# A change to a kernel

A Trainium2 kernel in raw Bass. Each change is traced through the code before it is run; then its result is given, and at the end why.

## The inputs

The reference program's inputs, by name, type and shape:

~~~text
x: float32 [6250, 256]
src: int32 [206250]
dst: int32 [206250]
L0_gnn_W: float32 [256, 256]
L0_gnn_b: float32 [256]
L0_gnn_mag_w: float32 [1, 256]
L0_gnn_mag_b: float32 [1]
L0_gnn_attn_w: float32 [1, 512]
L0_mix_Wq: float32 [4, 256, 256]
L0_mix_Wk: float32 [4, 256, 256]
L0_mix_Wv: float32 [4, 256, 256]
L0_mix_Wo: float32 [4, 256, 256]
L0_mix_bo: float32 [4, 256]
L0_mix_ln1_g: float32 [4, 256]
L0_mix_ln1_b: float32 [4, 256]
L0_mix_W1: float32 [4, 256, 1024]
L0_mix_b1: float32 [4, 1024]
L0_mix_W2: float32 [4, 1024, 256]
L0_mix_b2: float32 [4, 256]
L0_mix_ln2_g: float32 [4, 256]
L0_mix_ln2_b: float32 [4, 256]
L0_ffn_W_ih: float32 [1024, 256]
L0_ffn_W_hh: float32 [1024, 256]
L0_ffn_b_ih: float32 [1024]
L0_ffn_b_hh: float32 [1024]
L0_ffn_W_lin: float32 [2, 256]
L0_ffn_b_lin: float32 [2]
L0_ffn_fw_att: float32 [1, 256]
L0_ffn_bw_att: float32 [1, 256]
~~~

## The kernel

This version passes the check below. Parts that the changes do not touch are left out, as marked.

~~~python
from contextlib import ExitStack
import concourse.bass as bass
from concourse import mybir
from concourse.alu_op_type import AluOpType as ALU
ACT = mybir.ActivationFunctionType
AX = mybir.AxisListType
F32 = mybir.dt.float32
I32 = mybir.dt.int32
BF16 = mybir.dt.bfloat16
ds = bass.ds
N = 6250
D = 256
R = 125
NT = N // R
KC = D // 128
# ... lines 16 to 31 left out
GT = G4 // 128
# ... lines 33 to 37 left out
def steps(eng, step):
    step(0, 0, (0, 0, 0), first=True)
    with eng.Fori(0, NSTEP // NSLOT - 1) as i:
# ... lines 41 to 52 left out
def gps_kernel(nc, x, src, dst, gnn_w, gnn_b, mag_b, attn_w, wq, wk, wv, wo, bo, g1, b1n, w1, b1, w2, b2,
# ... lines 54 to 60 left out
    dst_pj = dst.rearrange("(p j) -> p j", j=EC)
    dst_sc = dst.rearrange("(a b) -> a b", b=SC)
    src_pj = src.rearrange("(p j) -> p j", j=EC)
    def bcast(ap, n):
        return ap.partition_broadcast(n)
    top = ExitStack()
    with top:
        def sem(name):
            return top.enter_context(nc.semaphore(name))
        def sb(ctx, name, shape, dt=F32):
            return ctx.enter_context(nc.sbuf_tensor(name, shape, dt))
        def ps(ctx, name, shape=(128, 512)):
            return ctx.enter_context(nc.psum_tensor(name, list(shape), F32))
        idn = sb(top, "idn", [128, 128])
        small = sb(top, "small", [128, 8])
        nid = sb(top, "nid", [R, NT])
        lastb = sb(top, "lastb", [R, R])
        endp, endi = sb(top, "endp", [R, NT]), sb(top, "endi", [R, NT], I32)
# ... lines 79 to 85 stand in the diff
        s_dve, s_act, s_pool = sem("s_dve"), sem("s_act"), sem("s_pool")
        s_eps = sem("s_eps")
        n_z, n_pt, n_zt = sem("n_z"), sem("n_pt"), sem("n_zt")
        s_var, s_sd = sem("s_var"), sem("s_sd")
        def row_stats(dve, rows, i):
            dve.bn_stats(bst[:, 0, :], rows).then_inc(s_dve, 1)
            dve.wait_ge(s_dve, 1)
            dve.sem_inc(s_dve, -1)
            dve.bn_aggr(agg[:, 0, :], bst[:, 0, :]).then_inc(s_dve, 1)
            dve.wait_ge(s_dve, 1)
            dve.sem_inc(s_dve, -1)
            dve.tensor_copy(mv[:, ds(i, 1), :], agg[:, 0:1, :]).then_inc(s_dve, 1)
            dve.wait_ge(s_dve, 1)
            dve.sem_inc(s_dve, -1)
        def rstd_act(act):
            act.wait_ge(s_var, 1)
            act.sem_inc(s_var, -1)
            act.activation(sd[:], mv[:, :, 1], ACT.Sqrt, bias=small[0:R, 0:1]).then_inc(s_sd, 1)
        def rstd_dve(dve):
            dve.nop().then_inc(s_var, 1)
            dve.wait_ge(s_sd, 1)
            dve.sem_inc(s_sd, -1)
            dve.reciprocal(rs[:], sd[:]).then_inc(s_dve, 1)
            dve.wait_ge(s_dve, 1)
            dve.sem_inc(s_dve, -1)
        def tile_of(buf, i, n=1):
            return buf[:, ds(i, n), :].rearrange("p a c -> p (a c)")
        with ExitStack() as mid:
            y = sb(mid, "y", [R, NT, D])
            with ExitStack() as ctx:
                wg = sb(ctx, "wg", [128, KC, D + 1])
                gb = sb(ctx, "gb", [R, D])
                asb = sb(ctx, "asb", [R, 2, D])
                magb = sb(ctx, "magb", [R, 1])
                z = sb(ctx, "z_g", [R, 2, D])
                zt = sb(ctx, "zt_g", [128, 2, KC, R])
                ss, mg, cf = sb(ctx, "ss", [R, NT]), sb(ctx, "mg", [R, NT]), sb(ctx, "cf", [R, NT])
                nrm = sb(ctx, "nrm", [R, NT])
                hrow = sb(ctx, "hrow", [R, 2, HW])
                junk = sb(ctx, "junk_g", [R, D])
                junk2 = sb(ctx, "junk2_g", [R, 2, D])
                pt = [ps(ctx, f"pt_g{b}") for b in range(2)]
                ph = [ps(ctx, f"ph_g{b}") for b in range(2)]
                g_ph, g_h, g_hf = (sem(f"g_{n}") for n in ("ph", "h", "hf"))
                g_ss, g_sig, g_row, g_st = sem("g_ss"), sem("g_sig"), sem("g_row"), [sem("g_st0"), sem("g_st1")]
                subd, lasti = sb(ctx, "subd", [R, SN], I32), sb(ctx, "lasti", [R, R], I32)
                cmp = sb(ctx, "cmp", [R, NT, R], BF16)
                pst, psti = sb(ctx, "pst", [R, NT]), sb(ctx, "psti", [R, NT], I32)
                sub, subc = sb(ctx, "sub", [R, NT, SN], I32), sb(ctx, "subc", [R, NT, SN], BF16)
                fin, finc = sb(ctx, "fin", [R, NT, SC], I32), sb(ctx, "finc", [R, NT, SC], BF16)
                g_sub, g_ids, g_idx, g_rows = sem("g_sub"), sem("g_ids"), sem("g_idx"), sem("g_rows")
                block = ctx.enter_context(nc.Block())
                @block.sync
                def _(sp):
                    loads = [(y[:], x.rearrange("(i p) c -> p i c", p=R)), (idn[:], ident),
                             (wg[:], gnn_w.rearrange("(k p) n -> p k n", p=128)), (gb[:], bcast(gnn_b, R)),
                             (asb[:, 0, :], bcast(attn_w[0, 0:D], R)), (asb[:, 1, :], bcast(attn_w[0, D:2 * D], R)),
                             (magb[:], bcast(mag_b, R))]
                    for to, frm in loads:
                        sp.dma_start(to, frm).then_inc(s_load, 16)
                    sp.wait_ge(s_load, 16 * len(loads))
                    sp.sem_inc(s_load, -(16 * len(loads)))
                    sp.nop().then_inc(g_hf, 1)
                    with sp.Fori(0, NT // 2) as i:
                        for b in range(2):
                            sp.wait_ge(g_row, 1)
                            sp.sem_inc(g_row, -1)
                            sp.dma_start(node_tab[ds(i * SR + b * R, R), :], hrow[:, b, :]).then_inc(g_st[b], 16)
                @block.gpsimd
                def _(pool):
                    pool.wait_ge(g_idx, 1)
                    for t in range(NT):
                        pool.indirect_dma_start(sub[:, t, :], None, sub_tab,
                                                bass.IndirectOffsetOnAxis(ap=psti[:, t:t + 1], axis=0)).then_inc(g_rows, 16)
                    pool.wait_ge(g_idx, 2)
                    for t in range(NT):
                        pool.indirect_dma_start(fin[:, t, :], None, dst_sc,
# ... lines 163 to 180 stand in the diff
                    with nc.allow_non_contiguous_dma(reason="the last edge of each stretch of 50"):
                        act.dma_start(subd[:], dst_pj.rearrange("p (a b) -> p a b", b=SC)[:, :, SC - 1]).then_inc(g_sub, 16)
                    act.wait_ge(g_sub, 16)
                    with nc.allow_non_contiguous_dma(reason="one integer per partition"):
                        act.dma_start(sub_tab, subd[:]).then_inc(g_sub, 16)
                        act.dma_start(last_tab, subd[:, SN - 1:SN]).then_inc(g_sub, 16)
                    act.wait_ge(g_sub, 48)
                    act.dma_start(lasti[:], bcast(last_tab.rearrange("p a -> (p a)"), R)).then_inc(g_ids, 16)
# ... lines 189 to 208 stand in the diff
                        a.then_inc(s_dve, 1)
                        dve.wait_ge(s_dve, 1)
                        dve.sem_inc(s_dve, -1)
                    dve.memset(small[:, 0:1], EPS).then_inc(s_eps, 1)
                    dve.wait_ge(g_ids, 32)
                    then(dve.tensor_copy(lastb[:], lasti[:]))
                    then(dve.tensor_tensor(cmp[:], lastb[:].unsqueeze(1).broadcast_to([R, NT, R]), nid[:].unsqueeze(2).broadcast_to([R, NT, R]),
                                           ALU.is_le))
                    then(dve.tensor_reduce(pst[:], cmp[:], AX.X, ALU.add))
                    then(dve.tensor_scalar(pst[:], pst[:], float(R - 1), None, ALU.min))
# ... lines 219 to 226 stand in the diff
                    then(dve.tensor_tensor(subc[:], sub[:], nid[:].unsqueeze(2).broadcast_to([R, NT, SN]), ALU.is_le))
                    then(dve.tensor_reduce(endp[:], subc[:], AX.X, ALU.add))
# ... lines 229 to 246 stand in the diff
                    dve.sem_inc(g_sig, -1)
                    dve.tensor_scalar(nrm[:], nrm[:], 1e-12, None, ALU.max).then_inc(s_dve, 1)
                    dve.wait_ge(s_dve, 1)
                    dve.sem_inc(s_dve, -1)
# ... lines 251 to 269 stand in the diff
                                                     hrow[:, b, D + 1:D + 2]).then_inc(g_row, 1)
                    dve.wait_ge(g_rows, 32 * NT)
                    then(dve.tensor_tensor(finc[:], fin[:], nid[:].unsqueeze(2).broadcast_to([R, NT, SC]), ALU.is_le))
                    then(dve.tensor_reduce(endp[:], finc[:], AX.X, ALU.add))
                    then(dve.scalar_tensor_tensor(endp[:], pst[:], float(SC), endp[:], ALU.mult, ALU.add))
                    then(dve.tensor_scalar(endp[:], endp[:], 1.0, 0.0, ALU.subtract, ALU.max))
                    dve.tensor_copy(endi[:], endp[:])
                    for b in range(2):
                        dve.wait_ge(g_st[b], 16)
                        dve.sem_inc(g_st[b], -16)
            with ExitStack() as ctx:
                srci = sb(ctx, "srci", [R, EC], I32)
                dstf = sb(ctx, "dstf", [R, EC])
                pen = sb(ctx, "pen", [R, EC])
                eb = [sb(ctx, f"eb{s}", [R, UC, EW]) for s in range(NSLOT)]
                eidx = [sb(ctx, f"eidx{s}", [R, UC], I32) for s in range(NSLOT)]
                emax, eden = sb(ctx, "emax", [R, NSLOT, UC + 1]), sb(ctx, "eden", [R, NSLOT, UC])
                eab, exb = sb(ctx, "eab", [R, NSLOT, 2 * UC]), sb(ctx, "exb", [R, NSLOT, 2 * UC])
                ecar = sb(ctx, "ecar", [R, D])
                e_in, e_init = sem("e_in"), sem("e_init")
                e_got = [sem(f"e_got{s}") for s in range(NSLOT)]
# ... lines 291 to 294 left out
                def edge_gather(pool, place):
# ... lines 296 to 298 left out
                    pool.tensor_copy(eidx[s][:, 0:n], srci[:, ds(c0, n)]).then_inc(s_pool, 1)
# ... lines 300 to 304 left out
                def edge_max(dve, place):
# ... lines 306 to 312 left out
                    dve.tensor_tensor_scan(emax[:, s, f + 1:], pen[:, ds(c0, n)], eb[s][:, 0:n, D], emax[:, s, f:f + 1],
                                           ALU.add, ALU.max).then_inc(s_dve, 1)
                    dve.wait_ge(s_dve, 1)
                    dve.sem_inc(s_dve, -1)
                    dve.tensor_tensor(eab[:, s, 0:n], emax[:, s, f:UC], pen[:, ds(c0, n)], ALU.add).then_inc(s_dve, 1)
                    dve.wait_ge(s_dve, 1)
                    dve.sem_inc(s_dve, -1)
                    dve.tensor_tensor(eab[:, s, 0:n], eab[:, s, 0:n], emax[:, s, f + 1:], ALU.subtract).then_inc(s_dve, 1)
                    dve.wait_ge(s_dve, 1)
                    dve.sem_inc(s_dve, -1)
                    dve.tensor_tensor(eab[:, s, n:2 * n], eb[s][:, 0:n, D], emax[:, s, f + 1:], ALU.subtract).then_inc(e_ab, 1)
                def edge_weigh(act, place):
# ... lines 325 to 330 left out
                    for j in range(n):
                        a = act.activation(eb[s][:, j, 0:D], eb[s][:, j, 0:D], ACT.Copy, scale=exb[:, s, n + j:n + j + 1])
                    a.then_inc(e_bv, 1)
                def edge_sum(dve, place):
# ... lines 335 to 339 left out
                    dve.tensor_tensor_scan(eden[:, s, f:], exb[:, s, 0:n], exb[:, s, n:2 * n], eden[:, o, UC - 1:UC], ALU.mult, ALU.add).then_inc(s_dve, 1)
# ... lines 341 to 344 left out
                    dve.tensor_copy(eb[s][:, 0:n, D + 2], dstf[:, ds(c0, n)])
                    for j in range(n):
                        before = ecar[:] if j == 0 else eb[s][:, j - 1, 0:D]
                        dve.scalar_tensor_tensor(eb[s][:, j, 0:D], before, exb[:, s, j:j + 1], eb[s][:, j, 0:D], ALU.mult, ALU.add).then_inc(s_dve, 1)
# ... lines 349 to 351 left out
                def edge_store(sp, place):
# ... lines 353 to 355 left out
                    sp.dma_start(edge_pj[:, ds(c0, n), :], eb[s][:, 0:n, :]).then_inc(e_free[s], 16)
                def units(eng, layer, which, do):
                    with eng.Fori(0, NSTEP // NSLOT) as i:
# ... lines 359 to 385 left out
                kn, kt_, za, zt = (sb(ctx, n, [128, KC]) for n in ("kn", "kt", "za", "zt_m"))
# ... lines 387 to 410 left out
                def bias_dve(dve, s, bias):
                    dve.tensor_tensor(tile_of(y, s * 2, 2), tile_of(y, s * 2, 2), flat(bias[:]), ALU.add).then_inc(s_dve, 1)
                    dve.wait_ge(s_dve, 1)
                    dve.sem_inc(s_dve, -1)
                def norm_dve(dve, s):
                    dve.wait_ge(m_zf, 1)
                    dve.sem_inc(m_zf, -1)
                    for j in range(2):
                        a = dve.tensor_scalar(z[:, j, :], tile_of(y, s * 2 + j), mv[:, ds(s * 2 + j, 1), 0], rs[:, ds(s * 2 + j, 1)],
                                              ALU.subtract, ALU.mult)
                    a.then_inc(m_z, 1)
                def norm_pe(pe):
                    pe.wait_ge(m_z, 1)
                    pe.sem_inc(m_z, -1)
                    for j in range(2):
                        for k in range(KC):
                            t = pe.transpose(p_t[:, k * SR + j * R:k * SR + j * R + R], z[:, j, k * 128:(k + 1) * 128], idn[0:R, 0:R])
                    t.then_inc(m_pt, 1)
                def norm_act(act, b, which):
                    act.wait_ge(m_pt, 1)
                    act.sem_inc(m_pt, -1)
                    for k in range(KC):
                        act.activation(ht[:, b, k, :], p_t[:, k * SR:(k + 1) * SR], ACT.Identity, bias=ln[:, 2 * which + 1, k:k + 1],
                                       scale=ln[:, 2 * which, k:k + 1]).then_inc(m_ht if k else m_zf, 1)
                def resid_dve(dve, s, free=None):
                    dve.wait_ge(m_o, 1)
                    dve.sem_inc(m_o, -1)
                    a = dve.tensor_tensor(tile_of(y, s * 2, 2), tile_of(y, s * 2, 2), p_o[0:R, :], ALU.add)
# ... lines 439 to 441 left out
                    for j in range(2):
                        a = dve.bn_stats(bst[:, j, :], tile_of(y, s * 2 + j))
# ... lines 444 to 448 left out
                    for j in range(2):
                        a = dve.bn_aggr(agg[:, j, :], bst[:, j, :])
# ... lines 451 to 453 left out
                    dve.tensor_copy(mv[:, ds(s * 2, 2), :], agg[:]).then_inc(s_dve, 1)
# ... lines 455 to 458 left out
                def _(sp):
# ... lines 460 to 467 left out
                    with sp.Fori(0, DEPTH) as layer:
                        def one(ap):
                            return ap[ds(layer, 1)].rearrange("a b -> (a b)")
                        loads = [(wab[:, i], w[ds(layer, 1)].rearrange("a (k p) n -> p (a k) n", p=128)) for i, w in enumerate((wq, wk, wv, wo))]
                        loads += [(bob[:, j, :], bcast(one(bo), R)) for j in range(2)] + [(b2b[:, j, :], bcast(one(b2), R)) for j in range(2)]
                        loads += [(w1s[:], w1[ds(layer, 1)].rearrange("a (k p) n -> p (a k) n", p=128)),
                                  (w2s[:], w2[ds(layer, 1)].rearrange("a (k p) n -> p (a k) n", p=128))]
# ... lines 475 to 488 left out
                def _(pool):
# ... lines 490 to 495 left out
                    with pool.Fori(0, DEPTH) as layer:
# ... lines 497 to 502 left out
                def _(pe):
                    def pass_a(s, b, unit, first=False, last=False):
                        def turn_ek():
                            pe.wait_ge(m_ek, 1)
                            pe.sem_inc(m_ek, -1)
                            for j in range(2):
                                for k in range(KC):
                                    t = pe.transpose(p_e[0:R, j * D + k * 128:j * D + (k + 1) * 128], ek[:, k, j * R:(j + 1) * R], idn[:])
# ... lines 511 to 544 left out
                    def pass_b(s, b, unit, first=False, last=False):
                        def turn_q():
                            pe.wait_ge(m_qn, 1)
                            pe.sem_inc(m_qn, -1)
                            for j in range(2):
                                for k in range(KC):
                                    t = pe.transpose(p_qt[:, k * SR + j * R:k * SR + (j + 1) * R], qn[:, j, k * 128:(k + 1) * 128], idn[0:R, 0:R])
# ... lines 552 to 609 left out
                    with pe.Fori(0, DEPTH):
# ... lines 611 to 614 left out
                        for k in range(KC):
                            t = pe.transpose(p_o[:, k * 128:(k + 1) * 128], cx[:, k, :], idn[:])
# ... lines 617 to 628 left out
                def _(act):
                    for place in AHEAD:
                        edge_weigh(act, place)
                    def pass_a(s, b, unit, first=False, last=False):
# ... lines 633 to 638 left out
                        act.activation(flat(vs[:, b]), p_v[0:R, :], ACT.Copy).then_inc(m_vs, 1)
                        act.wait_ge(m_mx, 1)
                        act.sem_inc(m_mx, -1)
                        act.activation(kf[:, b, :], kd[:, b, :], ACT.Exp, scale=QK_SCALE)
                        for k in range(KC):
                            a = act.activation(ek[:, k, :], p_k[:, k * SR:(k + 1) * SR], ACT.Exp, bias=kn[:, k:k + 1], scale=QK_SCALE,
                                               accum_out=kz[:, b, k:k + 1])
                        a.then_inc(m_ek, 1)
                    def pass_b(s, b, unit, first=False, last=False):
                        def turned():
                            act.wait_ge(m_pqt, 1)
                            act.sem_inc(m_pqt, -1)
                            act.activation(flat(qt[:]), p_qt[:, 0:KC * SR], ACT.Copy).then_inc(m_qt, 1)
                        if first:
                            norm_act(act, b, 0)
                        else:
                            turned()
# ... lines 656 to 659 left out
                        act.activation(qe[:], qs[:], ACT.Exp, scale=QK_SCALE).then_inc(m_qe, 1)
                        if unit:
                            edge_weigh(act, unit_place(0, 0, unit))
                        if last:
                            turned()
                    def pass_c(s, b, unit, first=False, last=False):
                        if first:
                            norm_act(act, b, 1)
                        for r in range(4):
                            act.wait_ge(m_f[r], 1)
                            act.sem_inc(m_f[r], -1)
                            for h in range(2):
                                a = act.activation(gt[:, b, 2 * r + h, :], p6[r][:, h * SR:(h + 1) * SR], ACT.Gelu,
                                                   bias=b1s[:, 2 * r + h:2 * r + h + 1])
# ... lines 674 to 678 left out
                    with act.Fori(0, DEPTH):
# ... lines 680 to 684 left out
                        act.activation(flat(cxt[:]), p_o[:, 0:KC * 128], ACT.Copy).then_inc(m_c3, 1)
# ... lines 686 to 692 left out
                def _(dve):
# ... lines 694 to 707 left out
                    dve.tensor_scalar(pen[:], pen[:], 1.0, BIG, ALU.subtract, ALU.mult).then_inc(s_dve, 1)
# ... lines 709 to 723 left out
                    def pass_a(s, b, unit, first=False, last=False):
# ... lines 725 to 728 left out
                        def k_max():
# ... lines 730 to 737 left out
                            dve.tensor_tensor(kd[:, b, :], km[:, 1 - b, :], km[:, b, :], ALU.subtract)
                            dve.tensor_scalar(kn[:], km[:, b, :], -QK_SCALE, None, ALU.mult).then_inc(m_mx, 1)
                        def context(cb):
                            dve.wait_ge(m_cx, 1)
                            dve.sem_inc(m_cx, -1)
                            for k in range(KC):
                                dve.scalar_tensor_tensor(cx[:, k, :], cx[:, k, :], kf[:, cb, k:k + 1], p_c[:, k * 128:(k + 1) * 128],
                                                         ALU.mult, ALU.add)
                            dve.tensor_tensor(zt[:], za[:], kf[:, cb, :], ALU.mult).then_inc(s_dve, 1)
                            dve.wait_ge(s_dve, 1)
                            dve.sem_inc(s_dve, -1)
                            dve.tensor_tensor(za[:], zt[:], kz[:, cb, :], ALU.add).then_inc(s_dve, 1)
# ... lines 750 to 774 left out
                    def pass_b(s, b, unit, first=False, last=False):
                        def q_max():
# ... lines 777 to 782 left out
                            dve.tensor_tensor(qs[:].rearrange("p (h d) -> p h d", d=DH), v, qmx[:].unsqueeze(2).broadcast_to([R, 2 * HEADS, DH]),
                                              ALU.subtract).then_inc(m_qs, 1)
                        def q_norm():
# ... lines 786 to 788 left out
                            dve.tensor_reduce(qsum[:], v, AX.X, ALU.add).then_inc(s_dve, 1)
# ... lines 790 to 822 left out
                    with dve.Fori(0, DEPTH) as layer:
# ... lines 824 to 827 left out
                        dve.reciprocal(zt[:], za[:]).then_inc(s_dve, 1)
                        dve.wait_ge(s_dve, 1)
                        dve.sem_inc(s_dve, -1)
                        for k in range(KC):
                            a = dve.scalar_tensor_tensor(cx[:, k, :], cx[:, k, :], zt[:, k:k + 1], blk[:], ALU.mult, ALU.mult)
# ... lines 833 to 844 left out
            with ExitStack() as ctx:
# ... lines 846 to 854 left out
                ss = sb(ctx, "ss_t", [R, NT])
                un, th, f1, f2 = (sb(ctx, n, [R, NT]) for n in ("un", "th_t", "f1", "f2"))
                junk = sb(ctx, "junk_t", [R, D])
                xt = sb(ctx, "xt", [R, 2, D])
                z = sb(ctx, "z_t", [R, 2, D])
                zt = sb(ctx, "zt_t", [128, 2, KC, R])
                wi_, wi = sb(ctx, "wi_", [128, KC, G4]), sb(ctx, "wi", [128, KC, GT, 128])
                gb, gb2, gsc = (sb(ctx, n, [128, GT]) for n in ("gb_", "gb2", "gsc"))
# ... lines 863 to 876 left out
                def _(sp):
# ... lines 878 to 880 left out
                    for q in range(4):
                        for g, v in ((gb, bih), (gb2, bhh)):
# ... lines 883 to 886 left out
                    with sp.Fori(0, NT // 2) as i:
                        for b in range(2):
                            sp.wait_ge(t_hrf[b], 1)
                            sp.sem_inc(t_hrf[b], -1)
                            sp.dma_start(hr[:, b, :], node_tab[ds(i * SR + b * R, R), :]).then_inc(t_hr[b], 16)
                    with sp.Fori(0, NT // 2) as i:
                        for b in range(2):
                            sp.wait_ge(t_xf[b], 1)
                            sp.sem_inc(t_xf[b], -1)
                            sp.dma_start(xt[:, b, :], x[ds(i * SR + b * R, R), :]).then_inc(t_x[b], 16)
                    sp.wait_ge(t_in, 16 * len(loads))
                    sp.nop().then_inc(t_go, 1)
                    with sp.Fori(0, NT // 2) as i:
                        for b in range(2):
                            sp.wait_ge(t_xo, 1)
                            sp.sem_inc(t_xo, -1)
                            sp.dma_start(xp_tab[ds(i * 2 + b, 1)].rearrange("a p n -> (a p) n"),
                                         xo[:, b].rearrange("p t c -> p (t c)")).then_inc(t_st[b], 16)
                @block.gpsimd
                def _(pool):
                    with pool.Fori(0, NT // 2) as i:
                        for b in range(2):
                            pool.wait_ge(t_erf[b], 1)
                            pool.sem_inc(t_erf[b], -1)
                            pool.tensor_copy(tidx[:, b:b + 1], endi[:, ds(i * 2 + b, 1)]).then_inc(s_pool, 1)
# ... lines 912 to 916 left out
                def _(pe):
                    pe.wait_ge(t_tail, 32)
                    pe.matmul(p_w[0:R, 0:R], tails[:, D + 1:D + 2].broadcast_to([R, R]), idn[0:R, 0:R], start=True, stop=True).then_inc(t_pm, 1)
                    with pe.Fori(0, NT):
                        pe.wait_ge(t_w, 1)
                        pe.sem_inc(t_w, -1)
                        pe.transpose(p_w[0:R, 0:R], wgt[:], idn[0:R, 0:R]).then_inc(t_pw, 1)
# ... lines 924 to 926 left out
                    with pe.Fori(0, NT // 2):
                        for b in range(2):
                            pe.wait_ge(n_z, 1)
                            pe.sem_inc(n_z, -1)
                            for k in range(KC):
                                t = pe.transpose(p_t[b][:, k * R:(k + 1) * R], z[:, b, k * 128:(k + 1) * 128], idn[0:R, 0:R])
                            t.then_inc(n_pt, 1)
                            pe.wait_ge(n_zt, 1)
                            pe.sem_inc(n_zt, -1)
                            for c in range(GT):
                                for k in range(KC):
                                    m = pe.matmul(p_x[2 * b + c // 4][:, (c % 4) * R:(c % 4 + 1) * R], wi[:, k, c, :], zt[:, b, k, :],
# ... lines 939 to 941 left out
                def _(act):
                    with act.Fori(0, NT // 2) as i:
                        for b in range(2):
# ... lines 945 to 948 left out
                            act.activation(wgt[:], mm[:, b, :], ACT.Exp, bias=c[:, b, 1:2]).then_inc(t_w, 1)
                            act.wait_ge(t_pw, 1)
                            act.sem_inc(t_pw, -1)
                            act.activation(wt[:], p_w[0:R, 0:R], ACT.Copy).then_inc(t_wt, 1)
                            act.wait_ge(t_u, 1)
                            act.sem_inc(t_u, -1)
                            act.activation(junk[:], tile_of(x1, i * 2 + b), ACT.Square, accum_out=ss[:, ds(i * 2 + b, 1)]).then_inc(t_sq, 1)
# ... lines 956 to 958 left out
                    act.activation(un[:], ss[:], ACT.Sqrt).then_inc(t_un, 1)
# ... lines 960 to 963 left out
                    with act.Fori(0, NT // 2):
                        for b in range(2):
                            act.wait_ge(n_pt, 1)
                            act.sem_inc(n_pt, -1)
                            act.activation(zt[:, b].rearrange("p k r -> p (k r)"), p_t[b][:, 0:KC * R], ACT.Copy).then_inc(n_zt, 1)
                @block.vector
                def _(dve):
# ... lines 971 to 978 left out
                    def weights(t, b, got):
                        dve.tensor_scalar(msk[:, b, :], lastb[:], nid[:, ds(t, 1)], None, ALU.is_equal).then_inc(s_dve, 1)
                        dve.wait_ge(s_dve, 1)
                        dve.sem_inc(s_dve, -1)
                        dve.scalar_tensor_tensor(msk[:, b, :], lposb[:], endp[:, ds(t, 1)], msk[:, b, :], ALU.is_lt, ALU.mult).then_inc(s_dve, 1)
                        dve.wait_ge(s_dve, 1)
                        dve.sem_inc(s_dve, -1)
                        dve.tensor_scalar(msk[:, b, :], msk[:, b, :], 1.0, BIG, ALU.subtract, ALU.mult).then_inc(s_dve, 1)
                        dve.wait_ge(s_dve, 1)
                        dve.sem_inc(s_dve, -1)
                        dve.tensor_tensor(mm[:, b, :], mtb[:], msk[:, b, :], ALU.add).then_inc(s_dve, 1)
# ... lines 990 to 999 left out
                        dve.tensor_tensor(c[:, b, 2:3], er[:, b, D + 1:D + 2], c[:, b, 0:1], ALU.subtract)
                        dve.wait_ge(t_hr[b], 16)
                        dve.sem_inc(t_hr[b], -16)
                        dve.tensor_tensor(c[:, b, 3:4], c[:, b, 0:1], hr[:, b, D + 1:D + 2], ALU.add).then_inc(s_dve, 1)
# ... lines 1004 to 1008 left out
                        dve.tensor_tensor(c[:, b, 3:4], c[:, b, 3:4], c[:, b, 4:5], ALU.subtract).then_inc(t_mm, 1)
                    def merge(t, b):
                        dve.wait_ge(t_ps, 1)
                        dve.sem_inc(t_ps, -1)
                        dve.scalar_tensor_tensor(us[:], er[:, b, 0:D + 1], c[:, b, 5:6], p_s[0:R, 0:D + 1], ALU.mult, ALU.add).then_inc(s_dve, 1)
                        dve.wait_ge(s_dve, 1)
                        dve.sem_inc(s_dve, -1)
                        dve.tensor_scalar(c[:, b, 7:8], us[:, D:D + 1], c[:, b, 6:7], 1e-10, ALU.mult, ALU.add).then_inc(s_dve, 1)
# ... lines 1017 to 1021 left out
                        dve.tensor_tensor(c[:, b, 4:5], er[:, b, D + 2:D + 3], nid[:, ds(t, 1)], ALU.is_equal).then_inc(s_dve, 1)
# ... lines 1023 to 1030 left out
                        dve.scalar_tensor_tensor(tile_of(x1, t), us[:, 0:D], c[:, b, 7:8], hr[:, b, 0:D], ALU.mult, ALU.add).then_inc(t_u, 1)
# ... lines 1032 to 1036 left out
                    with dve.Fori(0, NT // 2 - 1) as i:
# ... lines 1038 to 1061 left out
                    dve.tensor_scalar(f2[:], un[:], 1e-8, None, ALU.add).then_inc(s_dve, 1)
# ... lines 1063 to 1067 left out
                    dve.tensor_scalar(f2[:], f2[:], 0.95, 1.0, ALU.mult, ALU.subtract).then_inc(s_dve, 1)
# ... lines 1069 to 1076 left out
                    dve.scalar_tensor_tensor(f1[:], f2[:], 1.0, f1[:], ALU.add, ALU.mult).then_inc(s_dve, 1)
# ... lines 1078 to 1081 left out
                    with dve.Fori(0, NT // 2) as i:
                        for b in range(2):
                            t = i * 2 + b
                            dve.scalar_tensor_tensor(tile_of(x1, t), tile_of(x1, t), f1[:, ds(t, 1)], tile_of(y, t), ALU.mult, ALU.add).then_inc(s_dve, 1)
# ... lines 1086 to 1089 left out
                            dve.tensor_tensor(tile_of(x1, t), tile_of(x1, t), xt[:, b, :], ALU.add).then_inc(s_dve, 1)
# ... lines 1091 to 1093 left out
                            row_stats(dve, tile_of(x1, t), t)
# ... lines 1095 to 1102 left out
                    dve.tensor_tensor(gb[:], gb[:], gb2[:], ALU.add).then_inc(s_dve, 1)
                    dve.wait_ge(s_dve, 1)
                    dve.sem_inc(s_dve, -1)
                    dve.tensor_tensor(gb[:], gb[:], gsc[:], ALU.mult).then_inc(s_dve, 1)
# ... lines 1107 to 1116 left out
                    def normed(t, b):
                        dve.tensor_scalar(z[:, b, :], tile_of(x1, t), mv[:, ds(t, 1), 0], rs[:, ds(t, 1)],
                                          ALU.subtract, ALU.mult).then_inc(n_z, 1)
                    def projected(b):
# ... lines 1121 to 1124 left out
                        for h in range(2):
                            a = dve.tensor_tensor(xo[:, b, :, 4 * h:4 * h + 4].rearrange("p t c -> p c t"),
                                                  p_x[2 * b + h][:, 0:4 * R].rearrange("p (c t) -> p c t", c=4),
                                                  gb[:, 4 * h:4 * h + 4].unsqueeze(2).broadcast_to([128, 4, R]), ALU.add)
                        a.then_inc(t_xo, 1)
                    normed(0, 0)
                    with dve.Fori(0, NT // 2 - 1) as i:
                        normed(i * 2 + 1, 1)
                        projected(0)
                        normed(i * 2 + 2, 0)
                        projected(1)
                    normed(NT - 1, 1)
# ... lines 1137 to 1141 left out
        with ExitStack() as ctx:
            hist_ = sb(ctx, "hist", [128, KC, HB[1] + N])
            hist = hist_[:, :, HB[1]:]
            with ExitStack() as sub:
                wh = sb(sub, "wh", [128, KC, G4])
                xq = [sb(sub, f"xq{h}", [128, HB[h], GT]) for h in range(2)]
                ring = sb(sub, "ring", [128, TS, KC])
                cell = sb(sub, "cell", [128, TS, KC, 6])
                og, tc = sb(sub, "og", [128, 2, KC]), sb(sub, "tc", [128, 2, KC])
                cj = sb(sub, "cj", [128, KC, 4])
                part_of = ((0, 3), (3, 6), (6, 7), (7, 8))
                p_g = [[ps(sub, f"p_g{h}{n}") for n in range(4)] for h in range(2)]
                l_in, l_z, l_go, l_pe = sem("l_in"), sem("l_z"), sem("l_go"), sem("l_pe")
                l_x, l_xf = [sem("l_x0"), sem("l_x1")], [sem("l_xf0"), sem("l_xf1")]
                l_g = [sem(f"l_g{n}") for n in range(4)]
                l_s, l_c = ([sem(f"l_{n}{k}") for k in range(KC)] for n in ("s", "c"))
                l_h = [[sem(f"l_h{g}{k}") for k in range(KC)] for g in range(2)]
                l_o0, l_tc1 = sem("l_o0"), sem("l_tc1")
                l_hist, l_half = sem("l_hist"), sem("l_half")
# ... lines 1161 to 1167 stand in the diff
                def turn(s):
                    return (0, s + 1) if s < HG[0] else (1, s - HG[0] + 1)
                def gate_at(h, u, n):
                    c0, c1 = part_of[n]
                    return p_g[h][n][:, u * (c1 - c0) * W:(u + 1) * (c1 - c0) * W].rearrange("p (c w) -> p c w", w=W)
                @block.sync
                def _(sp):
                    def rows(h, tile, it):
                        c0 = h * HB[0] * GT
                        return xp_tab[ds(tile, 1), :, ds(it * (TS * GT) + c0, HB[h] * GT)].rearrange("a p n -> (a p) n")
                    def feed(h, tile, it):
                        sp.wait_ge(l_xf[h], 1)
                        sp.sem_inc(l_xf[h], -1)
                        sp.dma_start(xq[h][:].rearrange("p t c -> p (t c)"), rows(h, tile, it)).then_inc(l_x[h], 16)
                    sp.dma_start(wh[:], whh.rearrange("k p n -> p k n")).then_inc(l_in, 16)
                    sp.wait_ge(l_in, 16)
                    sp.sem_inc(l_in, -16)
# ... lines 1185 to 1187 left out
                    with sp.Fori(0, NT) as tile:
                        with sp.Fori(0, PER) as it:
# ... lines 1190 to 1196 left out
                def _(pe):
                    def place_x(h, n):
                        c0, c1 = part_of[n]
                        to = p_g[h][n][:, 0:HB[h] * (c1 - c0) * W].rearrange("p (t c w) -> p t c w", c=c1 - c0, w=W)
                        for q in range(4):
                            m = pe.matmul(to[32 * q:32 * q + 32, :, :, 0:W // 4], idn[:, 32 * q:32 * q + 32],
                                          xq[h][:, :, c0:c1].unsqueeze(3).broadcast_to([128, HB[h], c1 - c0, W // 4]),
# ... lines 1204 to 1216 left out
                    with pe.Fori(0, IT):
                        for s in range(TS):
                            h, u = place(s)
                            g, v = turn(s)
                            def gate(c, k, w=W):
# ... lines 1222 to 1256 left out
                def _(act):
                    act.wait_ge(l_z, 1)
                    act.activation(tc[:, 0, :], tc[:, 1, :], ACT.Tanh)
                    with act.Fori(0, IT):
# ... lines 1261 to 1283 left out
                def _(dve):
# ... lines 1285 to 1306 left out
                    with dve.Fori(0, IT):
                        for s in range(TS):
                            h, u = place(s)
                            def new_c(k):
                                dve.tensor_tensor_reduce(cj[:, k, :].rearrange("p (a b) -> p a b", a=2),
                                                         cell[:, s, k, 0:4].rearrange("p (a b) -> p a b", a=2),
                                                         cell[:, s, k, 4:6].unsqueeze(2).broadcast_to([128, 2, 2]),
                                                         0.5, 0.0, ALU.mult, ALU.add, cell[:, (s + 1) % TS, k, 5:6]).then_inc(l_c[k], 1)
                            def new_h(k):
                                dve.scalar_tensor_tensor(ring[:, s, k:k + 1], og[:, (s % 2), k:k + 1], 1.0, tc[:, (s % 2), k:k + 1],
                                                         ALU.add, ALU.mult).then_inc(l_h[turn((s + 1) % TS)[0]][k], 1)
# ... lines 1318 to 1337 left out
                def _(pool):
                    def keep(h, to):
# ... lines 1340 to 1342 left out
                        pool.tensor_copy(hist_[:, :, ds(to, HB[h])], ring[:, r0:r0 + HB[h], :].rearrange("p t k -> p k t")).then_inc(l_half, 1)
                    with pool.Fori(0, IT) as i:
# ... lines 1345 to 1357 left out
            o_in, o_go, o_pe, o_l, o_l0, o_f, o_t, o_pt, o_out, o_lf = (sem(f"o_{n}") for n in ("in", "go", "pe", "l", "l0", "f", "t", "pt", "out", "lf"))
# ... lines 1359 to 1363 left out
            def _(sp):
# ... lines 1365 to 1372 left out
                with sp.Fori(0, NT // 2) as i:
                    for b in range(2):
                        sp.wait_ge(o_out, 1)
                        sp.sem_inc(o_out, -1)
                        sp.dma_start(out[ds(i * SR + b * R, R), :], ot[:, b, :]).then_inc(o_st[b], 16)
# ... lines 1378 to 1380 left out
            def _(pe):
                pe.wait_ge(o_pe, 1)
                pe.sem_inc(o_pe, -1)
                with pe.Fori(0, NB) as i:
                    pe.wait_ge(o_lf, 1)
                    pe.sem_inc(o_lf, -1)
                    for l in range(2):
                        for k in range(KC):
                            m = pe.matmul(p_l[l][:, 0:TS_], wl[:, k, l:l + 1].broadcast_to([128, 128]), hist[:, k, ds(i * TS_, TS_)],
                                          start=(k == 0), stop=(k == KC - 1))
                    m.then_inc(o_l, 1)
                with pe.Fori(0, NT // 2):
                    for b in range(2):
                        pe.wait_ge(o_t, 1)
                        pe.sem_inc(o_t, -1)
                        for k in range(KC):
                            t = pe.transpose(p_r[b][0:R, k * 128:(k + 1) * 128], wv_[:, k, b * R:(b + 1) * R], idn[:])
                        t.then_inc(o_pt, 1)
            @block.scalar
            def _(act):
                with act.Fori(0, NB):
                    act.wait_ge(o_l, 1)
                    act.sem_inc(o_l, -1)
                    act.activation(l0[:, 0:TS_], p_l[0][:, 0:TS_], ACT.Identity, bias=bl[:, 0:1]).then_inc(o_l0, 1)
            @block.vector
            def _(dve):
# ... lines 1407 to 1419 left out
                with dve.Fori(0, NB) as i:
                    cols = ds(i * TS_, TS_)
                    dve.wait_ge(o_l0, 1)
                    dve.sem_inc(o_l0, -1)
                    dve.scalar_tensor_tensor(gl[:, 0:TS_], p_l[1][:, 0:TS_], bl[:, 1:2], l0[:, 0:TS_], ALU.add, ALU.is_gt).then_inc(s_dve, 1)
# ... lines 1425 to 1427 left out
                    for k in range(KC):
# ... lines 1429 to 1432 left out
                        dve.tensor_tensor_scan(inc[:, k, cols], ones[:], wv_[:, k, 0:TS_], tl[:, k:k + 1], ALU.mult, ALU.add).then_inc(s_dve, 1)
                        dve.wait_ge(s_dve, 1)
                        dve.sem_inc(s_dve, -1)
                        dve.tensor_copy(tl[:, k:k + 1], inc[:, k, ds(i * TS_ + TS_ - 1, 1)]).then_inc(s_dve, 1)
                        dve.wait_ge(s_dve, 1)
                        dve.sem_inc(s_dve, -1)
                        dve.tensor_tensor(wv_[:, k, 0:TS_], inc[:, k, cols], wv_[:, k, 0:TS_], ALU.subtract).then_inc(s_dve, 1)
# ... lines 1440 to 1444 left out
                        dve.tensor_tensor(h, h, wv_[:, k, 0:TS_], ALU.add).then_inc(s_dve, 1)
# ... lines 1446 to 1449 left out
                with dve.Fori(0, NT // 2) as i:
                    cols = ds(i * TS_, TS_)
                    for k in range(KC):
                        dve.tensor_scalar(inc[:, k, cols], inc[:, k, cols], tl[:, k:k + 1], -1.0, ALU.subtract, ALU.mult).then_inc(s_dve, 1)
                        dve.wait_ge(s_dve, 1)
                        dve.sem_inc(s_dve, -1)
                        dve.scalar_tensor_tensor(wv_[:, k, 0:TS_], inc[:, k, cols], fb[:, 1, k:k + 1], hist[:, k, cols], ALU.mult, ALU.add).then_inc(s_dve, 1)
# ... lines 1457 to 1459 left out
                    for b in range(2):
# ... lines 1461 to 1464 left out
                        dve.tensor_tensor(ot[:, b, :].rearrange("p (q k c) -> p q k c", q=4, k=KC),
                                          p_r[b][0:R, 0:D].rearrange("p (k q c) -> p q k c", k=KC, q=4),
                                          tile_of(x1, i * 2 + b).rearrange("p (q k c) -> p q k c", q=4, k=KC), ALU.add).then_inc(o_out, 1)
# ... lines 1468 to 1504 left out
~~~

## The check

Each version is built for the chip and then run in the instruction-level simulator with its race detector on. The run must end, and the outputs must be finite and agree with the reference within bounds. A version can fail by a data race, a semaphore race, a deadlock, NaN or inf, wrong values, a read of memory that it has not written, or a refusal by the build. The simulator fills memory that was never written with NaN and refuses most reads of bytes that still belong to an earlier tile.

## Change 1, to the kernel above

~~~diff
--- before.py
+++ after.py
@@ -79,7 +79,7 @@
         x1_all = sb(top, "x1", [128, NT, D])
         x1 = x1_all[0:R]
         mv = sb(top, "mv", [R, NT, 2])
-        bst, agg = sb(top, "bst", [R, 2, 6]), sb(top, "agg", [R, 2, 2])
+        bst, agg = sb(top, "bst", [R, 4, 6]), sb(top, "agg", [R, 2, 2])
         rs = sb(top, "rs", [R, NT])
         sd = sb(top, "sd", [R, NT])
         s_load = sem("s_load")
@@ -163,18 +163,27 @@
                                                 bass.IndirectOffsetOnAxis(ap=endi[:, t:t + 1], axis=0)).then_inc(g_rows, 16)
                 @block.tensor
                 def _(pe):
-                    with pe.Fori(0, NT // 2) as i:
-                        for b in range(2):
-                            pe.wait_ge(n_z, 1)
-                            pe.sem_inc(n_z, -1)
-                            for k in range(KC):
-                                t = pe.transpose(pt[b][:, k * R:(k + 1) * R], z[:, b, k * 128:(k + 1) * 128], idn[0:R, 0:R])
-                            t.then_inc(n_pt, 1)
-                            pe.wait_ge(n_zt, 1)
-                            pe.sem_inc(n_zt, -1)
-                            for k in range(KC):
-                                m = pe.matmul(ph[b][0:R, 0:D + 1], zt[:, b, k, :], wg[:, k, :], start=(k == 0), stop=(k == KC - 1))
-                            m.then_inc(g_ph, 1)
+                    def turned(b):
+                        pe.wait_ge(n_z, 1)
+                        pe.sem_inc(n_z, -1)
+                        for k in range(KC):
+                            t = pe.transpose(pt[b][:, k * R:(k + 1) * R], z[:, b, k * 128:(k + 1) * 128], idn[0:R, 0:R])
+                        t.then_inc(n_pt, 1)
+                    def dense(b):
+                        pe.wait_ge(n_zt, 1)
+                        pe.sem_inc(n_zt, -1)
+                        for k in range(KC):
+                            m = pe.matmul(ph[b][0:R, 0:D + 1], zt[:, b, k, :], wg[:, k, :], start=(k == 0), stop=(k == KC - 1))
+                        m.then_inc(g_ph, 1)
+                    turned(0)
+                    with pe.Fori(0, NT // 2 - 1):
+                        turned(1)
+                        dense(0)
+                        turned(0)
+                        dense(1)
+                    turned(1)
+                    dense(0)
+                    dense(1)
                 @block.scalar
                 def _(act):
                     act.dma_start(nid[:], node_id).then_inc(g_ids, 16)
@@ -189,20 +198,37 @@
                     act.wait_ge(s_eps, 1)
                     act.sem_inc(s_eps, -1)
                     rstd_act(act)
-                    with act.Fori(0, NT // 2) as i:
-                        for b in range(2):
-                            act.wait_ge(n_pt, 1)
-                            act.sem_inc(n_pt, -1)
-                            act.activation(zt[:, b].rearrange("p k r -> p (k r)"), pt[b][:, 0:KC * R], ACT.Copy).then_inc(n_zt, 1)
-                            act.wait_ge(g_h, 1)
-                            act.sem_inc(g_h, -1)
-                            act.activation(junk[:], tile_of(x1, i * 2 + b), ACT.Square, accum_out=ss[:, ds(i * 2 + b, 1)])
-                            act.activation(mg[:, ds(i * 2 + b, 1)], ph[b][0:R, D:D + 1], ACT.Identity, bias=magb[:]).then_inc(g_hf, 1)
+                    def turned(b):
+                        act.wait_ge(n_pt, 1)
+                        act.sem_inc(n_pt, -1)
+                        act.activation(zt[:, b].rearrange("p k r -> p (k r)"), pt[b][:, 0:KC * R], ACT.Copy).then_inc(n_zt, 1)
+                    def squares(t, b):
+                        act.wait_ge(g_h, 1)
+                        act.sem_inc(g_h, -1)
+                        act.activation(junk[:], tile_of(x1, t), ACT.Square, accum_out=ss[:, ds(t, 1)])
+                        act.activation(mg[:, ds(t, 1)], ph[b][0:R, D:D + 1], ACT.Identity, bias=magb[:]).then_inc(g_hf, 1)
+                    turned(0)
+                    with act.Fori(0, NT // 2 - 1) as i:
+                        turned(1)
+                        squares(i * 2, 0)
+                        turned(0)
+                        squares(i * 2 + 1, 1)
+                    turned(1)
+                    squares(NT - 2, 0)
+                    squares(NT - 1, 1)
                     act.drain().then_inc(s_act, 1)
                     act.wait_ge(s_act, 1)
                     act.sem_inc(s_act, -1)
                     act.activation(nrm[:], ss[:], ACT.Sqrt)
                     act.activation(mg[:], mg[:], ACT.Sigmoid).then_inc(g_sig, 1)
+                    act.wait_ge(g_h, 1)
+                    act.sem_inc(g_h, -1)
+                    with act.Fori(0, NT // 2) as i:
+                        for b in range(2):
+                            t = i * 2 + b
+                            act.wait_ge(g_st[b], 16)
+                            act.sem_inc(g_st[b], -16)
+                            act.activation(hrow[:, b, 0:D], tile_of(x1, t), ACT.Copy, scale=cf[:, ds(t, 1)]).then_inc(g_hf, 1)
                 @block.vector
                 def _(dve):
                     def then(a):
@@ -219,8 +245,13 @@
                     dve.tensor_copy(psti[:], pst[:]).then_inc(g_idx, 1)
                     dve.wait_ge(g_hf, 1)
                     dve.sem_inc(g_hf, -1)
-                    with dve.Fori(0, NT) as i:
-                        row_stats(dve, tile_of(y, i), i)
+                    for t in range(NT + 1):
+                        if t < NT:
+                            dve.bn_stats(bst[:, t % 4, :], y[:, t, :]).then_inc(s_dve, 1)
+                        if t > 0:
+                            dve.wait_ge(s_dve, t)
+                            dve.bn_aggr(mv[:, t - 1, :], bst[:, (t - 1) % 4, :])
+                    dve.sem_inc(s_dve, -NT)
                     rstd_dve(dve)
                     dve.nop().then_inc(g_hf, 1)
                     dve.wait_ge(g_rows, 16 * NT)
@@ -229,18 +260,31 @@
                     then(dve.tensor_scalar(endp[:], endp[:], float(SN - 1), None, ALU.min))
                     then(dve.scalar_tensor_tensor(pst[:], pst[:], float(SN), endp[:], ALU.mult, ALU.add))
                     dve.tensor_copy(endi[:], pst[:]).then_inc(g_idx, 1)
-                    with dve.Fori(0, NT // 2) as i:
-                        for b in range(2):
-                            t = i * 2 + b
-                            dve.tensor_scalar(z[:, b, :], tile_of(y, t), mv[:, ds(t, 1), 0], rs[:, ds(t, 1)],
-                                              ALU.subtract, ALU.mult).then_inc(n_z, 1)
-                            dve.wait_ge(g_ph, 1)
-                            dve.sem_inc(g_ph, -1)
-                            dve.wait_ge(g_hf, 1)
-                            dve.sem_inc(g_hf, -1)
-                            dve.tensor_tensor(tile_of(x1, t), ph[b][0:R, 0:D], gb[:], ALU.add).then_inc(g_h, 1)
-                            dve.tensor_copy(tile_of(y, t), z[:, b, :])
-                            row_stats(dve, z[:, b, :], t)
+                    def normed(t, b):
+                        dve.tensor_scalar(z[:, b, :], tile_of(y, t), mv[:, ds(t, 1), 0], rs[:, ds(t, 1)],
+                                          ALU.subtract, ALU.mult).then_inc(n_z, 1)
+                    def finished(t, b):
+                        dve.wait_ge(g_ph, 1)
+                        dve.sem_inc(g_ph, -1)
+                        dve.wait_ge(g_hf, 1)
+                        dve.sem_inc(g_hf, -1)
+                        dve.tensor_tensor(tile_of(x1, t), ph[b][0:R, 0:D], gb[:], ALU.add).then_inc(g_h, 1)
+                        dve.bn_stats(bst[:, b, :], z[:, b, :]).then_inc(s_dve, 1)
+                        dve.tensor_copy(tile_of(y, t), z[:, b, :])
+                        dve.wait_ge(s_dve, 1)
+                        dve.bn_aggr(agg[:, b, :], bst[:, b, :]).then_inc(s_dve, 1)
+                        dve.wait_ge(s_dve, 2)
+                        dve.sem_inc(s_dve, -2)
+                        dve.tensor_copy(mv[:, ds(t, 1), :], agg[:, b:b + 1, :])
+                    normed(0, 0)
+                    with dve.Fori(0, NT // 2 - 1) as i:
+                        normed(i * 2 + 1, 1)
+                        finished(i * 2, 0)
+                        normed(i * 2 + 2, 0)
+                        finished(i * 2 + 1, 1)
+                    normed(NT - 1, 1)
+                    finished(NT - 2, 0)
+                    finished(NT - 1, 1)
                     dve.wait_ge(g_hf, 1)
                     dve.sem_inc(g_hf, -1)
                     dve.wait_ge(g_sig, 1)
@@ -251,19 +295,13 @@
                     dve.reciprocal(cf[:], nrm[:]).then_inc(s_dve, 1)
                     dve.wait_ge(s_dve, 1)
                     dve.sem_inc(s_dve, -1)
-                    dve.scalar_tensor_tensor(cf[:], mg[:], 1.5, cf[:], ALU.mult, ALU.mult).then_inc(s_dve, 1)
-                    dve.wait_ge(s_dve, 1)
-                    dve.sem_inc(s_dve, -1)
+                    dve.scalar_tensor_tensor(cf[:], mg[:], 1.5, cf[:], ALU.mult, ALU.mult).then_inc(g_h, 1)
                     for b in range(2):
                         dve.nop().then_inc(g_st[b], 16)
                     with dve.Fori(0, NT // 2) as i:
                         for b in range(2):
-                            t = i * 2 + b
-                            dve.wait_ge(g_st[b], 16)
-                            dve.sem_inc(g_st[b], -16)
-                            dve.tensor_scalar(hrow[:, b, 0:D], tile_of(x1, t), cf[:, ds(t, 1)], None, ALU.mult).then_inc(s_dve, 1)
-                            dve.wait_ge(s_dve, 1)
-                            dve.sem_inc(s_dve, -1)
+                            dve.wait_ge(g_hf, 1)
+                            dve.sem_inc(g_hf, -1)
                             dve.tensor_tensor_reduce(junk2[:, 0, :], hrow[:, b, 0:D], asb[:, 0, :], 1.0, 0.0, ALU.mult, ALU.add,
                                                      hrow[:, b, D:D + 1])
                             dve.tensor_tensor_reduce(junk2[:, 1, :], hrow[:, b, 0:D], asb[:, 1, :], 1.0, 0.0, ALU.mult, ALU.add,
@@ -1161,7 +1199,7 @@
                 block = sub.enter_context(nc.Block())
                 IT = N // TS
                 PER = R // TS
-                W = 32
+                W = 16
                 HG = (3, 2)
                 def place(s):
                     return (0, s) if s < HB[0] else (1, s - HB[0])
~~~

### Trace

1. Hunks in order.
- `bst` grows from `[R, 2, 6]` to `[R, 4, 6]`, which is 48 bytes more per partition.
- PE: the loop is split into `turned` and `dense`, software-pipelined over `pt`, `ph`, `n_z`, `n_pt`, `n_zt`, `g_ph`.
- ACT: `turned` and `squares` get the same skew. A new tail loop writes `hrow[:, b, 0:D]` and uses `g_h`, `g_st`, `g_hf`.
- DVE: the first `row_stats` loop becomes an unrolled loop over `bst[:, t % 4]`, with `bn_aggr` straight into `mv` and a rising `s_dve`.
- DVE: `normed`/`finished` replace the main loop, using `z`, `x1`, `y`, `agg`, `mv`.
- DVE tail: `cf` now increments `g_h`; the scaling moves to ACT, and DVE waits `g_hf`.
- `W` goes from 32 to 16 in the recurrent phase's PSUM tiles.

2. `s_dve` in the unrolled loop. NT is 6250/125 = 50.
- At t=0, `bn_stats` 0 is issued. At t=1, `bn_stats` 1 is issued, then `dve.wait_ge(s_dve, 1)`, then `bn_aggr` 0. At t=25 the wait is for 25, so `bn_stats` 0..24 are done. At t=50 the wait is for 50, then `bn_aggr` 49.
- All increments come from one FIFO engine, so value t means the first t have completed. `dve.sem_inc(s_dve, -NT)` follows the wait for 50 and leaves 0. The count closes.

3. Does `bn_stats` t overwrite a `bst` slot still being read? Slot t%4 was read by `bn_aggr` t-4. Before `bn_stats` t issues, `wait_ge(s_dve, t-1)` has passed, so `bn_stats` t-2 is complete. That one was queued behind `bn_aggr` t-4. Four slots suffice.

4. Who completes `mv` before ACT reads it? In the old loop `row_stats` ended with `dve.tensor_copy(mv[:, ds(i, 1), :], agg[:, 0:1, :]).then_inc(s_dve, 1)` and a wait.
- The new line is `dve.bn_aggr(mv[:, t - 1, :], bst[:, (t - 1) % 4, :])`, with no increment. For t-1 up to 47, later `bn_stats` increments that are waited for cover it. `bn_aggr` 48 is queued before nothing but `bn_stats` 49's successors: at t=49 the order is `bn_stats` 49, wait 49, `bn_aggr` 48. At t=50 the wait for 50 covers `bn_stats` 49, which precedes `bn_aggr` 48. So both `bn_aggr` 48 and `bn_aggr` 49 are uncovered.
- Next come `dve.sem_inc(s_dve, -NT)` and, in `rstd_dve`, `dve.nop().then_inc(s_var, 1)`. The Trainium skill's PSUM page says that a nop runs on the sequencer, which waits only for earlier instructions to be dispatched, so its increment is no completion signal.
- ACT then passes `act.wait_ge(s_var, 1)` and runs `act.activation(sd[:], mv[:, :, 1], ACT.Sqrt, ...)`, which reads columns 48 and 49 of `mv`. No other semaphore joins those two writes to that read: `s_eps` was raised earlier. The DVE write and the ACT read are unordered. This is a data race on `mv`.

5. Does the code elsewhere treat nop as a completion? Before `act.activation(nrm[:], ss[:], ACT.Sqrt)` it uses `act.drain().then_inc(s_act, 1)` and a wait, so trailing work is joined by a drain there. The printed `rstd_dve` has no drain. The finding stands.

6. PE/ACT/DVE skew: can it deadlock?
- PE runs t0, t1, d0, t0', d1. DVE runs n0, n1, f0, n2, f1. ACT runs t0, t1, s0, t0', s1. f0 needs d0, which needs ACT's first t0. t0' needs n2 after f0. f1 needs d1 and the `g_hf` from s0. s1 needs f1.
- The last trips are t1, d0, d1 against f48, f49 and s48, s49. Counts are 50 each on `n_z`, `n_pt`, `n_zt`, `g_ph`. No cycle.

7. Buffer reuse in the skew.
- `zt[:, 0]` is rewritten by ACT after the `n_pt` of t0', which PE issued after d0; the Trainium skill's TensorE page has matmuls complete in program order.
- `pt[0]` is rewritten after d0 waited for `n_zt`.
- `ph[0]` is rewritten by d0', which waits for ACT's t0', itself behind s0; DVE's read in f0 precedes n2.
- `z[:, 0]` is rewritten by n2 after f0's `wait_ge(s_dve, 2)`, whose `bn_aggr` queued behind the `y` copy. PE's read ended before `g_ph`. All ordered.

8. `finished`: `bn_stats` makes `s_dve` 1, `bn_aggr` makes it 2, then -2. `mv` is copied from `agg` after the wait. `agg[:, b]` is next written two calls later, past further waits. Closed.

9. Tail semaphores.
- `g_h`: 50 increments for `squares` plus one from `cf`, against 51 waits.
- `g_st[b]`: one nop and 25 stores make 26; ACT takes 25 and DVE's closing wait takes one. DVE reaches it after 50 `g_hf` waits, each raised after ACT's decrement, so no early increment can satisfy it.
- `hrow[:, b, D:]` is written by DVE only after ACT waited for the store. `cf` is complete through its own `g_h` increment. Closed. `junk2` is rewritten by the same strict-FIFO engine and never read.

10. `W = 16` shrinks the PSUM extents and `W // 4` becomes 4. The gate matmuls and their readers are left out, so nothing is concluded there.

11. Ranking: the skew and the tail close. The early fault is step 4: the last two `bn_aggr` writes of `mv` reach ACT's `Sqrt` behind only a nop's increment. It lies on every schedule, near the start. The unordered access itself comes first. The forecast is a data race on `mv`; the remaining doubt is whether the simulator lets a nop complete only behind earlier DVE work.

Verdict before the run: it fails with a data race (chance of passing: 35 in 100).

### Result

The version failed with a data race.

~~~text
RaceCondition: Single-core race (core 0)
READ(mv) without proper synchronization with prior op WRITE(mv) which is DVE instruction #105, but this READ is only synchronized with DVE instructions through #104.
Prior Instruction I-719 : DVE BNStatsAggregate wait:S[s_dve]>=49 out=[dt.float32@mv_set+96:[[100, 125], [1, 2]]] in=[dt.float32@bst_set:[[24, 125], [1, 6]]] 
Current Instruction I-445 : ACT Activation out=[dt.float32@sd_set:[[50, 125], [1, 50]]] in=[dt.float32@mv_set+1:[[100, 125], [2, 50]], dt.float32@small_set:[[8, 125], [1, 1]], 1, 0] func=ActivationFunctionType.Sqrt  update:S[s_sd]++1
~~~

## Trying a fix

Step 4 found this: #105 writes `mv_set+96`, column 48, behind `wait:S[s_dve]>=49`; the `Sqrt` is ordered only through #104, `bn_stats` 49. Counting `bn_aggr` 49 covers both writes. The tail's `junk2[:, 0, :]` rewrite likewise lacks a completion wait, so one is added there.

~~~diff
--- before.py
+++ after.py
@@ -251,6 +251,8 @@
                         if t > 0:
                             dve.wait_ge(s_dve, t)
-                            dve.bn_aggr(mv[:, t - 1, :], bst[:, (t - 1) % 4, :])
-                    dve.sem_inc(s_dve, -NT)
+                            a = dve.bn_aggr(mv[:, t - 1, :], bst[:, (t - 1) % 4, :])
+                    a.then_inc(s_dve, 1)
+                    dve.wait_ge(s_dve, NT + 1)
+                    dve.sem_inc(s_dve, -(NT + 1))
                     rstd_dve(dve)
                     dve.nop().then_inc(g_hf, 1)
@@ -304,5 +306,7 @@
                             dve.sem_inc(g_hf, -1)
                             dve.tensor_tensor_reduce(junk2[:, 0, :], hrow[:, b, 0:D], asb[:, 0, :], 1.0, 0.0, ALU.mult, ALU.add,
-                                                     hrow[:, b, D:D + 1])
+                                                     hrow[:, b, D:D + 1]).then_inc(s_dve, 1)
+                            dve.wait_ge(s_dve, 1)
+                            dve.sem_inc(s_dve, -1)
                             dve.tensor_tensor_reduce(junk2[:, 1, :], hrow[:, b, 0:D], asb[:, 1, :], 1.0, 0.0, ALU.mult, ALU.add,
                                                      hrow[:, b, D + 1:D + 2]).then_inc(g_row, 1)
~~~

The last `bn_aggr` raises `s_dve` to 51, the wait takes 51 and the subtraction leaves 0, so both late `mv` writes finish before the nop raises `s_var`. The tail adds one increment and one decrement per tile and no space. The wait between the reduces also covers the previous tile's second one. The main remaining risk is `W = 16`, whose matmuls and readers are largely left out and which this race could have hidden. Chance of passing: 70 in 100.

The patched version passed the check.

The run confirms that the patch cures the race on `mv`, and that the check passes with `W = 16`; the patched version was not run on a chip. Nothing here proves that the tail hunk was needed: the failing run did not report `junk2`, and no run tested either hunk alone. That hunk makes a tile's second reduction wait for its first, though the two write different bytes. The skewed loops, the scaling on ACT and the unrolled statistics loop all stay.

## Why change 1 failed

The rule that decides the case is on the Trainium skill's PSUM page: a nop's increment shows only that earlier instructions were dispatched, not that they completed.

In the first kernel, `row_stats` ended with a `tensor_copy` into `mv` that incremented `s_dve`, and a wait on it, so every column was complete before the nop. On a chip ACT could read `mv` too early, by the same page; not run there.

The trace in hindsight. Step 4 decided it and holds. Step 11's doubt, whether a nop completes only behind earlier DVE work, is settled for the simulator: the nop's increment did not order ACT behind the last `bn_aggr` writes.

Step 9's "`junk2` is rewritten by the same strict-FIFO engine and never read" is weakly closed: queue order is not completion, and the removed `dve.wait_ge(s_dve, 1)` had stood between one tile's reductions and the next tile's. The failing run reported nothing on it. The patched version waits between a tile's two reductions instead, which completes the first before the next tile rewrites `junk2[:, 0, :]`; a version with the `mv` repair alone was not run. Step 10 left `W = 16` open on lines left out; the patched version keeps it and passes.

To carry over. When a per-item increment and wait are thinned out of an engine's loop, check which completion increment covers the last unincremented writes before another engine is released, and do not count a trailing nop as that increment.
